# A change to a kernel

A Trainium2 kernel in raw Bass. Each change is traced through the code before it is run; then its result is given, and at the end why.

## The inputs

The reference program's inputs, by name, type and shape:

~~~text
x: float32 [2, 2048, 512]
cond_8: float32 [2, 8]
L0_cond_weight: float32 [8, 512, 512]
L0_cond_mask: float32 [512, 512]
L0_cond_bias: float32 [512]
L0_ffn_w_gate: float32 [2048, 512]
L0_ffn_w_up: float32 [2048, 512]
L0_ffn_w_down: float32 [512, 2048]
~~~

## The kernel

This version passes the check below. Parts that the changes do not touch are left out, as marked.

~~~python
from contextlib import ExitStack
import concourse.bass as bass
from concourse import mybir
F32 = mybir.dt.float32
BF16 = mybir.dt.bfloat16
F16 = mybir.dt.float16
ALU = mybir.AluOpType
ACT = mybir.ActivationFunctionType
AX = mybir.AxisListType
P = 128
BATCH, SEQ, HID, INNER, G = 2, 2048, 512, 2048, 8
TILES = BATCH * SEQ // P
HALF = TILES // BATCH
KH = HID // P
CH = INNER // 512
KI = INNER // P
PIECES = 4
T16 = P // G
BLOCKS = P // T16
EARLY = 6
FIRST = 3
XSLOTS = 8
COND_BANKS = 8
LATE = TILES - 2
AHEAD = 12
HSLOTS = 3
QSLOTS = 4
SUM_TILE = (8, 14, 21)
SUM_BANK = (10 % 8, 16 % 8, 23 % 8)
ROUND = 12582912.0
QMAX = 127.0
FLOOR = 1e-5
GATE, UP, MIX = 0, 2, 6
A, B, GA, GB, LAST = 4, 5, (0, 6), (1, 7), (6, 7)
GFIRST = 3
GROUPS = HALF - GFIRST
GSTEP = 2 * GFIRST
LATE_SLICES = {(0, 1): (0, 0), (0, 3): (0, 1), (1, 0): (0, 2), (1, 1): (0, 3), (1, 3): (1, 0), (2, 0): (1, 1),
               (2, 1): (1, 2), (2, 2): (1, 3)}
PAIRS = HALF - 1
NB = HID // 2
KB = KI // 2
QBUF = 4
LOOP = range(2, 7)
def build(nc, xT, x, y_col, wcond, mask, bias, w_gate, w_up, w_down, out):
    with ExitStack() as ctx:
        def sb(name, shape, dt):
            return ctx.enter_context(nc.sbuf_tensor(name, shape, dt))
        def sem(name):
            return ctx.enter_context(nc.semaphore(name))
        tern_gate = sb("tern_gate", [P, CH, KH, 512], F16)
        tern_up = sb("tern_up", [P, CH, KH, 512], F16)
        tern_down = sb("tern_down", [P, KI, HID], F16)
        mask_sb = tern_down[:, :, :].rearrange("p a n -> p (a n)").bitcast(F32).rearrange("p (b k n) -> p b k n", b=BATCH, k=KH)
        w_bot = sb("w_bot", [P, BATCH, KH, HID], F32)
        qT = sb("qT", [P, TILES, KH, P], F16)
        xT_sb = sb("xT_sb", [P, XSLOTS, KH, P], F32)
        wc = sb("wc", [P, KH, BLOCKS, HID], F32)
        raw_a = wc[:, 0:2].rearrange("p k g n -> p (k g n)").rearrange("p (a n) -> p a n", a=PIECES)
        raw_b = wc[:, 2:4].rearrange("p k g n -> p (k g n)").rearrange("p (a n) -> p a n", a=PIECES)
        low = wc[:, 0:2].rearrange("p k g n -> p (k g n)")
        combo = low[:, 0:4096].bitcast(F16).rearrange("p (i k n) -> p i k n", i=4, k=KB)
        q2T = low[:, 4096:8192].bitcast(F16).rearrange("p (b k n) -> p b k n", b=QBUF, k=KI)
        area = wc[:, 2:4].rearrange("p k g n -> p (k g n)")
        prod = area[:, 0:4096].rearrange("p (b n) -> p b n", b=2)
# ... lines 66 to 78 left out
        h_sb = sb("h_sb", [P, HSLOTS, HID], F32)
# ... lines 80 to 95 left out
        out_unit = sb("out_unit", [P, TILES], F32)
# ... lines 97 to 103 left out
        x_tail = q_sb[:, :].rearrange("p a n -> p (a n)").bitcast(F32).rearrange("p (b n) -> p b n", b=2)
        ps = ctx.enter_context(nc.psum_tensor("ps", [P, 8, 512], F32))
# ... lines 106 to 112 left out
        s_q2T = [sem(f"s_q2T{i}") for i in range(2)]
# ... lines 114 to 141 left out
        prod_ready = sem("prod_ready")
# ... lines 143 to 163 left out
        unit_done = sem("unit_done")
        s_xtail = sem("s_xtail")
        s_last = sem("s_last")
# ... lines 167 to 169 left out
        plain_psum = sem("plain_psum")
        last_ready = sem("last_ready")
# ... lines 172 to 180 left out
        def _(sp):
            def load_xT(t):
                if t >= XSLOTS:
                    sp.wait_ge(cond_psum, t - XSLOTS + 1)
                sp.dma_start(xT_sb[:, t % XSLOTS], xT[t]).then_inc(s_xT[t % XSLOTS], 16)
            def load_mask(b, k):
                sp.dma_start(mask_sb[:, b, k], mask[b, :, k]).then_inc(s_mask[b][k], 16)
            def load_wc(k):
                for i in range(4 if k > 0 else 0):
                    sp.dma_start(wc[:, k, 2 * i:2 * i + 2], wcond[k, :, 2 * i:2 * i + 2]).then_inc(s_wc[k][i], 16)
                load_mask(0, k)
            def load_raw(m, src, a):
                sp.dma_start(raws[m][:, a], src[a]).then_inc(s_raw[m][a], 16)
            def transpose_q(t):
                sp.wait_ge(q_ready, t + 1)
                sp.dma_start_transpose(qT[:, t], q_sb[:, t % QSLOTS]).then_inc(s_qT[t % QSLOTS], 16)
            sp.dma_start(y_sb[:, :], y_col).then_inc(s_small, 16)
            load_wc(0)
            for t in range(FIRST):
# ... lines 200 to 205 left out
            for t in range(EARLY, XSLOTS):
                load_xT(t)
            sp.dma_start(bias_sb[:, :], bias.partition_broadcast(P)).then_inc(s_bias, 16)
            for a in range(PIECES):
                if a % 2 == 0:
                    sp.wait_ge(mix_psum, 2 * (a // 2 + 1))
                load_raw(0, w_gate, a)
            for a in range(PIECES):
                if a % 2 == 0:
                    sp.wait_ge(mix_psum, 2 * (a // 2 + 3))
                if a == 0:
                    for t in range(XSLOTS, XSLOTS + 3):
# ... lines 218 to 223 left out
                load_raw(1, w_up, a)
            for t in range(LATE):
                if t + AHEAD < TILES:
                    load_xT(t + AHEAD)
                transpose_q(t)
                if t in (20, 21):
                    sp.dma_start(x_res[:, t - 20], x[t - 20]).then_inc(s_xres[t - 20], 16)
                if 9 <= t < 9 + PIECES:
                    sp.wait_ge(tern_done, t - 8)
                    load_raw(2, w_down, t - 9)
            def transpose_q2(t):
                if t >= QBUF:
                    sp.wait_ge(down_psum, 7 * ((t - QBUF) // 2 + 1))
                for half in range(2):
                    sp.wait_ge(q2_ready[half], t + 1)
                    sp.dma_start_transpose(q2T[:, t % QBUF, KB * half:KB * half + KB, :],
                                           q2[:, 1024 * half:1024 * half + 1024]).then_inc(s_q2T[half], 16)
            def store(t):
                par = t % 2
                sp.wait_ge(result_ready, t + 1)
                sp.dma_start(out[t], result[:, par]).then_inc(s_store[par], 16)
                if t + 2 < LATE:
                    sp.dma_start(x_res[:, par], x[t + 2]).then_inc(s_xres[par], 16)
            for s in range(1, TILES):
                if s == TILES - 1:
                    transpose_q2(s - 1)
                if s % 2 == 1 and s >= 5:
                    store(s - 5)
                    store(s - 4)
                if s < TILES - 1:
                    transpose_q2(s - 1)
                if s in (2, 3):
                    transpose_q(LATE + s - 2)
                if s == 4:
                    for q in range(QSLOTS):
                        sp.wait_ge(s_qT[q], 16 * (TILES // QSLOTS))
                    for i in range(2):
                        sp.dma_start(x_tail[:, i], x[LATE + i]).then_inc(s_xtail, 16)
            transpose_q2(TILES - 1)
            for t in (LATE - 2, LATE - 1):
                store(t)
            for i in range(2):
                sp.wait_ge(last_ready, i + 1)
                sp.dma_start(out[LATE + i], h_sb[:, i]).then_inc(s_last, 16)
            for par in range(2):
                sp.wait_ge(s_store[par], 16 * PAIRS)
            sp.wait_ge(s_last, 32)
        @block.gpsimd
        def _(pool):
            nc.gpsimd.memset(ident[:, :], 0.0).then_inc(ident_zero, 1)
            pool.wait_ge(ident_zero, 1)
            nc.gpsimd.affine_select(out=ident[:, :], in_=ident[:, :], compare_op=ALU.not_equal, fill=1.0, base=0,
                                    pattern=[[-1, P]], channel_multiplier=1).then_inc(ident_ready, 1)
            nc.gpsimd.memset(ones[:, :], 1.0).then_inc(ones_ready, 1)
            def combine_gate(q):
                b11, b12 = tern_gate[:, q, 0:2], tern_gate[:, q + 2, 0:2]
                b21, b22 = tern_gate[:, q, 2:4], tern_gate[:, q + 2, 2:4]
                combos, done = gcombo[q], gcombo_ready[q]
                pool.wait_ge(tern_done, PIECES)
                if q == 0:
                    pool.wait_ge(cond_psum, TILES)
                nc.gpsimd.tensor_tensor(combos[:, 0], b12, b11, ALU.subtract).then_inc(done, 1)
                nc.gpsimd.tensor_tensor(combos[:, 2], b22, b12, ALU.subtract).then_inc(done, 1)
                pool.wait_ge(done, 1)
                nc.gpsimd.tensor_tensor(combos[:, 1], b22, combos[:, 0], ALU.subtract).then_inc(done, 1)
                pool.wait_ge(done, 3)
                nc.gpsimd.tensor_tensor(combos[:, 3], b21, combos[:, 1], ALU.subtract).then_inc(done, 1)
            for m in range(3):
                pool.wait_ge(mean_step, 3 * (m + 1))
                for a in range(PIECES):
                    nc.gpsimd.tensor_scalar(raws[m][:, a], raws[m][:, a], w_inv[:, m:m + 1], ROUND, ALU.mult, ALU.add
                                            ).then_inc(scaled, 1)
            b11, b12 = tern_down[:, 0:KB, 0:NB], tern_down[:, 0:KB, NB:HID]
            b21, b22 = tern_down[:, KB:KI, 0:NB], tern_down[:, KB:KI, NB:HID]
            pool.wait_ge(tern_done, 3 * PIECES)
            nc.gpsimd.tensor_tensor(combo[:, 0], b12, b11, ALU.subtract).then_inc(combo_ready, 1)
# ... lines 300 to 305 left out
            def unit_of(t):
                pool.wait_ge(p_col, 3 * t + 1)
                nc.gpsimd.tensor_scalar(out_unit[:, t:t + 1], p_max[:, t % 2:t % 2 + 1], up_step[:, t:t + 1], w_mean[:, 2:3],
                                        ALU.mult, ALU.mult).then_inc(unit_done, 1)
            def finish_first(j):
                pool.wait_ge(c11_out, j + 1)
                pool.wait_ge(c12_out, j + 1)
                pool.wait_ge(s_xres[0], 16 * j + 16)
                nc.gpsimd.tensor_tensor(result[:, 0], result[:, 0], x_res[:, 0], ALU.add).then_inc(result_ready, 1)
            def scale_c22(j):
                pool.wait_ge(c22_done, j + 1)
                nc.gpsimd.tensor_scalar(result[:, 1, NB:HID], result[:, 1, NB:HID], out_unit[:, 2 * j + 1:2 * j + 2], 1.0,
                                        ALU.mult, ALU.mult).then_inc(c22_scaled, 1)
            def finish_second(j):
                pool.wait_ge(c21_out, j + 1)
                pool.wait_ge(c22_scaled, j + 1)
                pool.wait_ge(s_xres[1], 16 * j + 16)
                nc.gpsimd.tensor_tensor(result[:, 1], result[:, 1], x_res[:, 1], ALU.add).then_inc(result_ready, 1)
            def add_tiles(g, i):
                t0, t1, b = GSTEP + 2 * g, GSTEP + 2 * g + 1, g % 2
                a11, a12, a21, a22 = qT[:, t0, 0:2], qT[:, t0, 2:4], qT[:, t1, 0:2], qT[:, t1, 2:4]
                if i == 0:
                    if g == 0:
                        pool.wait_ge(cond_psum, TILES)
                        for q in range(QSLOTS):
                            pool.wait_ge(s_qT[q], 16 * ((LATE - 1 - q) // QSLOTS + 1))
                    if g == GROUPS - 1:
                        for q in range(QSLOTS):
# ... lines 334 to 364 left out
        def _(act):
            def abs_sum_piece(m, a):
                act.wait_ge(s_raw[m][a], 16)
                if m == 2 and a == 0:
                    act.wait_ge(w_bot0_ready, KH)
                    act.wait_ge(w_bot1_ready, KH)
                nc.scalar.activation(abs_out[m][:, a], raws[m][:, a], ACT.Abs, accum_out=abs_sum[:, m, a:a + 1]
                                     ).then_inc(abs_done, 1)
            def cond_round(t):
                slot, q = t % HSLOTS, t % QSLOTS
                act.wait_ge(h_col, 3 * t + 3)
                nc.scalar.activation(h_sb[:, slot], h_sb[:, slot], ACT.Copy, bias=ROUND, scale=h_inv[:, slot:slot + 1]
                                     ).then_inc(h_rounded, 1)
                act.wait_ge(h_rounded, t + 1)
                if t >= QSLOTS:
                    act.wait_ge(s_qT[q], 16 * (t // QSLOTS))
                nc.scalar.activation(q_sb[:, q], h_sb[:, slot], ACT.Copy, bias=-ROUND).then_inc(q_ready, 1)
            def unit_column(s):
                return gate_unit[:, s:s + 1]
            def silu_chunk(s, i):
                n = 4 * s + i
                act.wait_ge(gate_psum, n + 1)
                if s == 0 and i == 0:
                    act.wait_ge(units_ready, 4)
                if n >= 2:
                    act.wait_ge(prod_ready, n - 1)
                bank = (GATE, GATE + 1)[i % 2] if s < GSTEP - 1 else GB[i % 2]
                nc.scalar.activation(silu[:, n % 2], ps[:, bank], ACT.Silu, scale=unit_column(s)).then_inc(silu_ready, 1)
            def copy_gshared(g, q):
                act.wait_ge(group_psum[q], 7 * g + 1)
                if g > 0:
                    act.wait_ge(gc22_done[q], g)
                nc.scalar.activation(gshared[:, q], ps[:, GA[q]], ACT.Copy).then_inc(gshared_copied[q], 1)
            def copy_gseed(g, q):
                act.wait_ge(group_psum[q], 7 * g + 2)
                if g == 0:
                    act.wait_ge(silu_ready, 4 * GSTEP)
                nc.scalar.activation(ps[:, GB[q]], ps[:, GA[q]], ACT.Copy).then_inc(gseed_copied[q], 1)
            def silu_block(g, q, i):
                s = GSTEP + 2 * g
# ... lines 405 to 410 left out
                if g > 0 or i >= 2:
                    act.wait_ge(prod_ready, 4 * s + q + (-3, -1, 1, 3)[i])
                source = (ps[:, GB[q]], ps[:, GB[q]], ps[:, GA[q]], gc22[:, q])[i]
                nc.scalar.activation(gsilu[:, q, i % 2], source, ACT.Silu, scale=unit_column(s + i // 2)
                                     ).then_inc(gsilu_ready[q], 1)
            def round_tile(t, par):
                act.wait_ge(p_col, 3 * t + 3)
                nc.scalar.activation(prod[:, par], prod[:, par], ACT.Copy, bias=ROUND, scale=p_scale[:, par:par + 1]
                                     ).then_inc(p_rounded, 1)
            def convert(t, par, half):
                if t < TILES - 1:
                    act.wait_ge(p_rounded, t + 1)
                else:
                    act.wait_ge(last_rounded, half + 1)
                if t > 0:
                    act.wait_ge(s_q2T[half], 16 * t)
                nc.scalar.activation(q2[:, 1024 * half:1024 * half + 1024], prod[:, par, 1024 * half:1024 * half + 1024],
                                     ACT.Copy, bias=-ROUND).then_inc(q2_ready[half], 1)
            def copy_shared(j):
                act.wait_ge(down_psum, 7 * j + 1)
                if j > 0:
                    act.wait_ge(c22_done, j)
                nc.scalar.activation(shared, ps[:, A, 0:NB], ACT.Copy).then_inc(shared_copied, 1)
            def copy_seed(j):
                act.wait_ge(down_psum, 7 * j + 2)
                if j > 0:
                    act.wait_ge(c12_out, j)
                nc.scalar.activation(ps[:, B, 0:NB], ps[:, A, 0:NB], ACT.Copy).then_inc(seed_copied, 1)
            def scale_c11(j):
                act.wait_ge(down_psum, 7 * j + 3)
                act.wait_ge(unit_done, 2 * j + 1)
                if j > 0:
                    act.wait_ge(s_store[0], 16 * j)
                nc.scalar.activation(result[:, 0, 0:NB], ps[:, B, 0:NB], ACT.Copy, scale=out_unit[:, 2 * j:2 * j + 1]
                                     ).then_inc(c11_out, 1)
            def scale_c12(j):
                act.wait_ge(down_psum, 7 * j + 5)
                nc.scalar.activation(result[:, 0, NB:HID], ps[:, B, 0:NB], ACT.Copy, scale=out_unit[:, 2 * j:2 * j + 1]
                                     ).then_inc(c12_out, 1)
            def scale_c21(j):
                act.wait_ge(down_psum, 7 * j + 7)
                act.wait_ge(unit_done, 2 * j + 2)
                if j > 0:
                    act.wait_ge(s_store[1], 16 * j)
                nc.scalar.activation(result[:, 1, 0:NB], ps[:, A, 0:NB], ACT.Copy, scale=out_unit[:, 2 * j + 1:2 * j + 2]
                                     ).then_inc(c21_out, 1)
            def odd_step(s):
                j = (s - 3) // 2 if s >= 3 else None
                g = (s - GSTEP) // 2 if s >= GSTEP else None
                nxt = (s + 1 - GSTEP) // 2 if GSTEP - 1 <= s < TILES - 1 else None
                if g is not None:
                    for i in (2, 3):
                        for q in range(2):
                            silu_block(g, q, i)
                else:
                    silu_chunk(s, 0)
                    silu_chunk(s, 1)
                if s >= 5:
                    scale_c21(j - 1)
                if s == GSTEP - 1:
                    silu_chunk(s, 2)
                if nxt is not None:
                    for q in range(2):
                        copy_gshared(nxt, q)
                if s == GSTEP - 1:
                    silu_chunk(s, 3)
                round_tile(s - 1, 0)
                if s < GSTEP - 1:
                    silu_chunk(s, 2)
                if j is not None:
                    copy_shared(j)
                if nxt is not None:
                    for q in range(2):
                        copy_gseed(nxt, q)
                if s < GSTEP - 1:
                    convert(s - 1, 0, 0)
                    silu_chunk(s, 3)
                    convert(s - 1, 0, 1)
                    if j is not None:
                        copy_seed(j)
                else:
                    copy_seed(j)
                    convert(s - 1, 0, 0)
                if s == TILES - 1:
                    convert(s - 1, 0, 1)
                if s == 3:
                    cond_round(LATE + 1)
            def even_step(s):
                j = (s - 4) // 2 if s >= 4 else None
                g = (s - GSTEP) // 2 if s >= GSTEP else None
                if g is not None:
                    for q in range(2):
                        silu_block(g, q, 0)
                else:
                    silu_chunk(s, 0)
                    silu_chunk(s, 1)
                if s > 0:
                    round_tile(s - 1, 1)
                if j is not None:
                    scale_c11(j)
                if g is not None:
                    convert(s - 2, 0, 1)
                    for q in range(2):
                        silu_block(g, q, 1)
                else:
                    silu_chunk(s, 2)
                if s > 0:
                    convert(s - 1, 1, 0)
                if j is not None:
                    scale_c12(j)
                if s > 0:
                    convert(s - 1, 1, 1)
                if g is None:
                    silu_chunk(s, 3)
                if s == 2:
                    cond_round(LATE)
            for i in range(4):
                nc.scalar.dma_start(wc[:, 0, 2 * i:2 * i + 2], wcond[0, :, 2 * i:2 * i + 2]).then_inc(s_wc[0][i], 16)
# ... lines 529 to 552 left out
        def _(dve):
            def mix_weights():
                dve.wait_ge(ident_ready, 1)
                nc.vector.tensor_reduce(fold[:, :], ident[:, :].rearrange("p (g m) -> p m g", m=T16), AX.X, ALU.add
                                        ).then_inc(fold_ready, 1)
                nc.vector.tensor_reduce(half_on[:, :], ident[:, :].rearrange("p (c h m) -> p h c m", h=2, m=T16), AX.XY,
                                        ALU.add).then_inc(half_ready, 1)
                dve.wait_ge(s_small, 16)
                dve.wait_ge(fold_ready, 1)
                for i, b in enumerate((0, 1, 0)):
                    nc.vector.tensor_scalar(mix_w[:, T16 * i:T16 * i + T16], fold[:, :], y_sb[:, b:b + 1], None, ALU.mult
                                            ).then_inc(mix_w_ready, 1)
                dve.wait_ge(half_ready, 1)
            def merge_halves(k):
                for b in range(BATCH):
                    dve.wait_ge(mix_psum, 2 * k + 2)
                    dve.wait_ge(half_copied, 2 * k + b + 1)
                    nc.vector.scalar_tensor_tensor(out=w_bot[:, b, k], in0=ps[:, MIX + 1], scalar=half_on[:, 1 - b:2 - b],
                                                   in1=w_bot[:, b, k], op0=ALU.mult, op1=ALU.add).then_inc(half_merged, 1)
                    if b == 0:
                        apply_mask(0, k, w_bot0_ready)
            def apply_mask(b, k, done):
                dve.wait_ge(half_merged, 2 * k + b + 1)
                dve.wait_ge(s_mask[b][k], 16)
                nc.vector.tensor_tensor(w_bot[:, b, k], w_bot[:, b, k], mask_sb[:, b, k], ALU.mult).then_inc(done, 1)
            def weight_mean(m):
                dve.wait_ge(abs_all_done, m + 1)
                nc.vector.tensor_reduce(w_mean[:, 3:4], ps[:, SUM_BANK[m], 0:PIECES], AX.X, ALU.add).then_inc(mean_step, 1)
                dve.wait_ge(mean_step, 3 * m + 1)
                nc.vector.tensor_scalar(w_mean[:, m:m + 1], w_mean[:, 3:4], 1.0 / (HID * INNER), FLOOR, ALU.mult, ALU.max
                                        ).then_inc(mean_step, 1)
                dve.wait_ge(mean_step, 3 * m + 2)
                nc.vector.reciprocal(w_inv[:, m:m + 1], w_mean[:, m:m + 1]).then_inc(mean_step, 1)
            def ternary_piece(m, a):
                n = PIECES * m + a
                dve.wait_ge(scaled, PIECES * (m + 1))
                nc.vector.tensor_scalar(terns[m][:, a], raws[m][:, a], -ROUND, 1.0, ALU.add, ALU.min).then_inc(clipped, 1)
                dve.wait_ge(clipped, n + 1)
                nc.vector.tensor_scalar(terns[m][:, a], terns[m][:, a], -1.0, None, ALU.max).then_inc(tern_done, 1)
            def cond_tile(t):
                slot = t % HSLOTS
                dve.wait_ge(cond_psum, t + 1)
                if t >= HSLOTS:
                    dve.wait_ge(q_ready, t - HSLOTS + 1)
                nc.vector.tensor_tensor(h_sb[:, slot], ps[:, t % COND_BANKS], bias_sb[:, :], ALU.add).then_inc(h_ready, 1)
                dve.wait_ge(h_ready, t + 1)
                nc.vector.tensor_reduce(h_max[:, slot:slot + 1], h_sb[:, slot], AX.X, ALU.max, apply_absolute_value=True
# ... lines 600 to 604 left out
                nc.vector.reciprocal(h_inv[:, slot:slot + 1], h_unit[:, t:t + 1]).then_inc(h_col, 1)
            def units(half):
                cut = slice(HALF * half, HALF * half + HALF)
                dve.wait_ge(mean_step, 6)
                dve.wait_ge(h_col, 3 * HALF * (half + 1))
                nc.vector.tensor_scalar(gate_unit[:, cut], h_unit[:, cut], w_mean[:, 0:1], None, ALU.mult
                                        ).then_inc(units_ready, 1)
                nc.vector.tensor_scalar(up_step[:, cut], h_unit[:, cut], w_mean[:, 1:2], 1.0 / QMAX, ALU.mult, ALU.mult
                                        ).then_inc(units_ready, 1)
                dve.wait_ge(units_ready, 4 * half + 2)
                nc.vector.reciprocal(step_inv[:, cut], up_step[:, cut]).then_inc(units_ready, 1)
                dve.wait_ge(units_ready, 4 * half + 3)
                nc.vector.tensor_scalar(p_floor[:, cut], step_inv[:, cut], FLOOR / QMAX, None, ALU.mult
                                        ).then_inc(units_ready, 1)
            def column(tensor, s):
                return tensor[:, s:s + 1] if isinstance(s, int) else tensor[:, bass.ds(s, 1)]
            def add_blocks(j, i, b0, b1):
                first = isinstance(j, int) and j == 0
                a11, a12 = q2T[:, b0, 0:KB], q2T[:, b0, KB:KI]
                a21, a22 = q2T[:, b1, 0:KB], q2T[:, b1, KB:KI]
                if i == 0:
                    for half in range(2):
                        dve.wait_ge(s_q2T[half], 32 * j + 32)
                if not first:
                    dve.wait_ge(down_psum, 7 * j - (6, 3, 1, 2)[i])
                if i in (1, 3):
                    dve.wait_ge(sum_ready, 4 * j + (0, 1, 0, 2)[i])
                in0, in1, op = ((a21, a22, ALU.add), (qsum[:, 0], a11, ALU.subtract), (a11, a21, ALU.subtract),
                                (a12, qsum[:, 1], ALU.subtract))[i]
                nc.vector.tensor_tensor(qsum[:, i], in0, in1, op).then_inc(sum_ready, 1)
            def sum_seed(j):
                dve.wait_ge(down_psum, 7 * j + 4)
                dve.wait_ge(shared_copied, j + 1)
                dve.wait_ge(c11_out, j + 1)
                nc.vector.tensor_tensor(ps[:, B, 0:NB], ps[:, A, 0:NB], shared, ALU.add).then_inc(seed_summed, 1)
            def sum_c22(j):
                first = isinstance(j, int) and j == 0
                dve.wait_ge(down_psum, 7 * j + 6)
                if not first:
                    dve.wait_ge(s_store[1], 16 * j)
                nc.vector.tensor_tensor(result[:, 1, NB:HID], ps[:, A, 0:NB], shared, ALU.add).then_inc(c22_done, 1)
            def finish_last(i):
                dve.wait_ge(plain_psum, 1 + i)
                dve.wait_ge(s_xtail, 32)
                dve.wait_ge(unit_done, TILES)
                nc.vector.scalar_tensor_tensor(out=h_sb[:, i], in0=ps[:, LAST[i]], scalar=column(out_unit, LATE + i),
                                               in1=x_tail[:, i], op0=ALU.mult, op1=ALU.add).then_inc(last_ready, 1)
            def product(s, par, i, g=None):
                if g is None:
                    dve.wait_ge(silu_ready, 4 * s + i + 1)
                    source = silu[:, i % 2]
                else:
                    dve.wait_ge(gsilu_ready[i % 2], 4 * g + 2 * par + i // 2 + 1)
                    source = gsilu[:, i % 2, i // 2]
                dve.wait_ge(up_psum, 4 * s + i + 1)
                if i % 2 == 0 and not (isinstance(s, int) and s < 2):
                    dve.wait_ge(q2_ready[i // 2], s - 1)
                nc.vector.tensor_tensor(prod[:, par, 512 * i:512 * i + 512], ps[:, UP + i % 2], source, ALU.mult
                                        ).then_inc(prod_ready, 1)
            def sum_gseed(g, q):
                dve.wait_ge(group_psum[q], 7 * g + 4)
                dve.wait_ge(gshared_copied[q], g + 1)
                dve.wait_ge(gsilu_ready[q], 4 * g + 1)
                nc.vector.tensor_tensor(ps[:, GB[q]], ps[:, GA[q]], gshared[:, q], ALU.add).then_inc(gseed_summed[q], 1)
            def sum_gc22(g, q):
                first = isinstance(g, int) and g == 0
                dve.wait_ge(group_psum[q], 7 * g + 5)
                if not first:
                    dve.wait_ge(gsilu_ready[q], 4 * g)
                nc.vector.tensor_tensor(gc22[:, q], ps[:, GA[q]], gshared[:, q], ALU.add).then_inc(gc22_done[q], 1)
            def largest(s, par, i, lo, hi):
                dve.wait_ge(prod_ready, 4 * s + hi)
                nc.vector.tensor_reduce(p_part[:, par, i:i + 1], prod[:, par, 512 * lo:512 * hi], AX.X, ALU.max,
                                        apply_absolute_value=True).then_inc(part_ready, 1)
            def step(s, par, late=None, j=None, b0=0, g=None):
# ... lines 680 to 715 left out
            def round_last():
                dve.wait_ge(p_col, 3 * TILES)
                for half in range(2):
                    cut = prod[:, 1, 1024 * half:1024 * half + 1024]
                    nc.vector.tensor_scalar(cut, cut, p_scale[:, 1:2], ROUND, ALU.mult, ALU.add).then_inc(last_rounded, 1)
            mix_weights()
            for k in range(KH):
# ... lines 723 to 733 left out
                if t in mean_after:
                    weight_mean(mean_after[t])
                if t == HALF - 1:
                    units(0)
            step(0, 0)
            step(1, 1)
            step(2, 0, LATE)
            step(3, 1, LATE + 1, j=0, b0=0)
            units(1)
            dve.wait_ge(units_ready, 8)
            for s in range(4, 4 * LOOP[0]):
                step(s, s % 2, j=(s - 4 + s % 2) // 2, b0=(s - 4 + s % 2) % QBUF,
                     g=(s - GSTEP) // 2 if s >= GSTEP else None)
            with dve.Fori(LOOP[0], LOOP[-1] + 1, 1) as u:
                step(4 * u, 0, j=2 * u - 2, b0=0, g=2 * u - GFIRST)
                step(4 * u + 1, 1, j=2 * u - 1, b0=2, g=2 * u - GFIRST)
                step(4 * u + 2, 0, j=2 * u - 1, b0=2, g=2 * u + 1 - GFIRST)
                step(4 * u + 3, 1, j=2 * u, b0=0, g=2 * u + 1 - GFIRST)
            for s in range(4 * LOOP[-1] + 4, TILES):
                step(s, s % 2, j=(s - 4 + s % 2) // 2, b0=(s - 4 + s % 2) % QBUF, g=(s - GSTEP) // 2)
            round_last()
            sum_seed(PAIRS - 1)
            add_blocks(PAIRS - 1, 2, (LATE - 2) % QBUF, (LATE - 1) % QBUF)
            sum_c22(PAIRS - 1)
            for i in range(2):
                finish_last(i)
        @block.tensor
        def _(pe):
            def cond_products(t, ks):
                for k in ks:
                    ins = nc.tensor.matmul(ps[:, t % COND_BANKS], xT_sb[:, t % XSLOTS, k], w_bot[:, t // HALF, k],
                                           start=(k == 0), stop=(k == KH - 1))
                    if k == KH - 1:
                        ins.then_inc(cond_psum, 1)
            def mix_products(k):
                if k > 0:
                    pe.wait_ge(half_copied, 2 * k)
                    pe.wait_ge(half_merged, 2 * k)
                for half in range(2):
                    for c in range(4):
                        if half == 0:
                            pe.wait_ge(s_wc[k][c], 16)
                        ins = nc.tensor.matmul(ps[32 * c:32 * c + 32, MIX + half], mix_w[:, T16 * half:T16 * half + 32],
                                               wc[:, k, 2 * c + half], start=True, stop=True)
                    ins.then_inc(mix_psum, 1)
            def early_products(k, tiles):
                pe.wait_ge(w_bot0_ready, k + 1)
                for t in tiles:
                    if k == 0:
                        pe.wait_ge(s_xT[t], 16)
                    cond_products(t, [k])
            def tile_of(t, k):
                return qT[:, t, k] if isinstance(t, int) else qT[:, bass.ds(t, 1), k].rearrange("p a n -> p (a n)")
            def gate_chunk(s, i):
                if not (s == 0 and i < 2):
                    pe.wait_ge(silu_ready, 4 * s + i - 1)
                bank = GATE + i % 2
# ... lines 791 to 796 left out
                for k in range(KH):
                    ins = nc.tensor.matmul(ps[:, bank], tile_of(s, k), tern_gate[:, i, k], start=(k == 0), stop=(k == KH - 1))
                ins.then_inc(gate_psum, 1)
            def up_chunk(s, i):
                if not (isinstance(s, int) and s == 0 and i < 2):
                    pe.wait_ge(prod_ready, 4 * s + i - 1)
                for k in range(KH):
                    ins = nc.tensor.matmul(ps[:, UP + i % 2], tile_of(s, k), tern_up[:, i, k], start=(k == 0), stop=(k == KH - 1))
                ins.then_inc(up_psum, 1)
            def chunk(s, i):
                gate_chunk(s, i)
                up_chunk(s, i)
            def group_product(g, q, i, t0, b):
# ... lines 810 to 828 left out
                for k in range(2):
# ... lines 830 to 836 left out
                    ins = nc.tensor.matmul(ps[:, bank], tile, weight, start=(i < 2 and k == 0), stop=(k == 1),
                                           skip_group_check=(i >= 2))
                ins.then_inc(group_psum[q], 1)
            def down_product(j, i, b0, b1):
                first = isinstance(j, int) and j == 0
                if i == 0 and not first:
                    pe.wait_ge(c21_out, j)
                if i == 1:
                    pe.wait_ge(shared_copied, j + 1)
                if i == 2:
                    pe.wait_ge(seed_copied, j + 1)
                if i == 4:
                    pe.wait_ge(seed_summed, j + 1)
                if i == 6:
                    pe.wait_ge(c22_done, j + 1)
                if i in (1, 2):
                    pe.wait_ge(s_q2T[i - 1], 32 * j + 16)
                if i == 6:
                    pe.wait_ge(s_q2T[1], 32 * j + 32)
                if i in (0, 3, 4, 5):
                    pe.wait_ge(sum_ready, 4 * j + (1, 0, 0, 2, 3, 4)[i])
                bank = (A, A, B, A, B, A, A)[i]
                for k in range(KB):
                    tile, weight = ((qsum[:, 0, k], combo[:, 0, k]), (q2T[:, b0, k], tern_down[:, k, 0:NB]),
                                    (q2T[:, b0, KB + k], tern_down[:, KB + k, 0:NB]), (qsum[:, 1, k], combo[:, 1, k]),
                                    (qsum[:, 3, k], tern_down[:, KB + k, NB:HID]), (qsum[:, 2, k], combo[:, 2, k]),
                                    (q2T[:, b1, KB + k], combo[:, 3, k]))[i]
                    ins = nc.tensor.matmul(ps[:, bank, 0:NB], tile, weight, start=(i < 2 and k == 0), stop=(k == KB - 1),
                                           skip_group_check=(i >= 2))
                ins.then_inc(down_psum, 1)
            def down_plain(t, half):
                pe.wait_ge(s_q2T[half], 16 * t + 16)
                for k in range(KB * half, KB * half + KB):
                    ins = nc.tensor.matmul(ps[:, LAST[t - LATE]], q2T[:, t % QBUF, k], tern_down[:, k], start=(k == 0),
                                           stop=(k == KI - 1))
                if half == 1:
                    ins.then_inc(plain_psum, 1)
            pe.wait_ge(mix_w_ready, 3)
            mix_products(0)
            early_products(0, range(FIRST))
            for k in range(1, KH):
                mix_products(k)
                early_products(k - 1, range(FIRST, EARLY))
                early_products(k, range(FIRST))
            early_products(KH - 1, range(FIRST, EARLY))
            def abs_total(m):
                if m == 0:
                    pe.wait_ge(ones_ready, 1)
                pe.wait_ge(h_ready, SUM_TILE[m] + 2 - COND_BANKS + 1)
                pe.wait_ge(abs_done, PIECES * (m + 1))
                nc.tensor.matmul(ps[:, SUM_BANK[m], 0:PIECES], ones[:, :], abs_sum[:, m], start=True, stop=True
                                 ).then_inc(abs_all_done, 1)
            for t in range(EARLY, LATE):
                if t in SUM_TILE:
                    abs_total(SUM_TILE.index(t))
                pe.wait_ge(s_xT[t % XSLOTS], 16 * (t // XSLOTS + 1))
                if t == MIX:
                    pe.wait_ge(half_copied, 2 * KH)
                elif t == MIX + 1:
                    pe.wait_ge(half_merged, 2 * KH)
                else:
                    pe.wait_ge(h_ready, t - COND_BANKS + 1)
                if t == HALF:
# ... lines 900 to 904 left out
            for s in range(3):
                if s < 2:
                    pe.wait_ge(s_qT[s], 16)
                else:
                    for q in range(QSLOTS):
                        pe.wait_ge(s_qT[q], 16 * ((LATE - 1 - q) // QSLOTS + 1))
                for c in range(CH):
                    if s == 0:
                        pe.wait_ge(tern_done, PIECES + c + 1)
                        if c < 2:
                            pe.wait_ge(h_ready, LATE - 3 + c)
                    chunk(s, c)
                    if (s, c) in LATE_SLICES:
# ... lines 918 to 921 left out
                        cond_products(t, [k])
            pe.wait_ge(h_ready, LATE)
            def step(s, odd, j, b0, g, gb):
                first = isinstance(j, int) and j == 0
                for i in range(CH):
# ... lines 927 to 938 left out
                    if odd:
# ... lines 940 to 943 left out
                        if i >= 1 and g is not None:
                            for q in range(2):
                                group_product(g + 1, q, i - 1, s + 1, 1 - gb)
                    else:
                        down_product(j, i + 2, b0, b0 + 1)
                        if g is not None:
                            for n in ((3,), (4, 5), (), (6,))[i]:
                                for q in range(2):
                                    group_product(g, q, n, s, gb)
            pe.wait_ge(combo_ready, 4)
            step(3, 1, 0, 0, None, 0)
            for s in range(4, 4 * LOOP[0]):
                g = (s - GSTEP) // 2
                step(s, s % 2, (s - 4 + s % 2) // 2, (s - 4 + s % 2) % QBUF, g if s >= GSTEP - 1 else None, g % 2)
            with pe.Fori(LOOP[0], LOOP[-1] + 1, 1) as u:
                step(4 * u, 0, 2 * u - 2, 0, 2 * u - GFIRST, GFIRST % 2)
                step(4 * u + 1, 1, 2 * u - 1, 2, 2 * u - GFIRST, GFIRST % 2)
                step(4 * u + 2, 0, 2 * u - 1, 2, 2 * u + 1 - GFIRST, 1 - GFIRST % 2)
                step(4 * u + 3, 1, 2 * u, 0, 2 * u + 1 - GFIRST, 1 - GFIRST % 2)
            for q in range(QSLOTS):
                pe.wait_ge(s_qT[q], 16 * (TILES // QSLOTS))
            for s in range(4 * LOOP[-1] + 4, TILES):
                g = (s - GSTEP) // 2
                step(s, s % 2, (s - 4 + s % 2) // 2, (s - 4 + s % 2) % QBUF, g if s < TILES - 1 else None, g % 2)
            b0 = (LATE - 2) % QBUF
            down_product(PAIRS - 1, 2, b0, b0 + 1)
            down_product(PAIRS - 1, 3, b0, b0 + 1)
            for half in range(2):
                down_plain(LATE, half)
            down_product(PAIRS - 1, 4, b0, b0 + 1)
            down_product(PAIRS - 1, 5, b0, b0 + 1)
            down_plain(LATE + 1, 0)
            down_product(PAIRS - 1, 6, b0, b0 + 1)
            down_plain(LATE + 1, 1)
def kernel(x, cond_8, L0_cond_weight, L0_cond_mask, L0_cond_bias, L0_ffn_w_gate, L0_ffn_w_up, L0_ffn_w_down):
    import numpy as np
    import concourse.bacc as bacc
    from concourse.bass_utils import run_bass_kernel_spmd
    def a(v):
        return np.ascontiguousarray(v)
    x = np.asarray(x)
    tiles = x.reshape(TILES, P, HID)
    swap = np.arange(P) ^ T16
    xT = tiles.reshape(TILES, P, KH, P).transpose(0, 3, 2, 1)
    xT = np.concatenate([xT[:HALF], xT[HALF:][:, swap]])
    mask = np.asarray(L0_cond_mask).reshape(HID, KH, P).transpose(2, 1, 0)
    arrays = {
        "xT": a(xT),
        "x": a(tiles),
        "y_col": a(np.repeat(np.asarray(cond_8).T, T16, axis=0)),
        "wcond": a(np.asarray(L0_cond_weight).reshape(G, HID, KH, BLOCKS, T16).transpose(2, 0, 4, 3, 1).reshape(KH, P, BLOCKS, HID)),
        "mask": a(np.stack([mask, mask[swap]])),
        "bias": a(np.asarray(L0_cond_bias)),
        "w_gate": a(np.asarray(L0_ffn_w_gate).reshape(CH, 512, KH, P).transpose(0, 3, 2, 1).reshape(PIECES, P, 2048)),
        "w_up": a(np.asarray(L0_ffn_w_up).reshape(CH, 512, KH, P).transpose(0, 3, 2, 1).reshape(PIECES, P, 2048)),
        "w_down": a(np.asarray(L0_ffn_w_down).reshape(HID, PIECES, 4, P).transpose(1, 3, 2, 0).reshape(PIECES, P, 2048)),
    }
    nc = bacc.Bacc("TRN2", target_bir_lowering=False, num_devices=1)
    aps = {n: nc.dram_tensor(n, v.shape, mybir.dt.from_np(v.dtype), kind="ExternalInput").ap() for n, v in arrays.items()}
    out = nc.dram_tensor("out", (TILES, P, HID), F32, kind="ExternalOutput").ap()
    build(nc, *aps.values(), out)
    r = run_bass_kernel_spmd(nc, [arrays], core_ids=[0])
    return r.results[0]["out"].reshape(BATCH, SEQ, HID)
~~~

## The check

Each version is built for the chip and then run in the instruction-level simulator with its race detector on. The run must end, and the outputs must be finite and agree with the reference within bounds. A version can fail by a data race, a semaphore race, a deadlock, NaN or inf, wrong values, a read of memory that it has not written, or a refusal by the build. The simulator fills memory that was never written with NaN and refuses most reads of bytes that still belong to an earlier tile. The race detector takes semaphore waits and drains, with what follows from them, as order. Queue order serves between TensorE's matmuls and transposes, except in the row-tile case below; on another engine it does not order a compute instruction's write after an earlier compute instruction's read, whatever the distance. It also counts as data races, when nothing orders them, two engines on one PSUM bank and 32-partition quadrant, reads included; two matmuls from different row tiles of one tiling mode into one bank and quadrant; and two Pool instructions in which different Q7 cores both read or both write the same 16 partitions, the cores being counted from each operand's start partition. A wait on an engine's compute instruction covers its earlier compute instructions. Most reads of SBUF or PSUM bytes last written under another tensor's name are refused, padding included.

## Change 1, to the kernel above

~~~diff
--- before.py
+++ after.py
@@ -31,7 +31,7 @@
 QMAX = 127.0
 FLOOR = 1e-5
 GATE, UP, MIX = 0, 2, 6
-A, B, GA, GB, LAST = 4, 5, (0, 6), (1, 7), (6, 7)
+A, B, GA, GB, LAST = 4, 5, (0, 6), (1, 7), (6, 7, UP)
 GFIRST = 3
 GROUPS = HALF - GFIRST
 GSTEP = 2 * GFIRST
@@ -245,10 +245,10 @@
                 if t + 2 < LATE:
                     sp.dma_start(x_res[:, par], x[t + 2]).then_inc(s_xres[par], 16)
             for s in range(1, TILES):
-                if s == TILES - 1:
-                    transpose_q2(s - 1)
                 if s % 2 == 1 and s >= 5:
                     store(s - 5)
+                    if s == TILES - 1:
+                        transpose_q2(s - 1)
                     store(s - 4)
                 if s < TILES - 1:
                     transpose_q2(s - 1)
@@ -262,12 +262,15 @@
             transpose_q2(TILES - 1)
             for t in (LATE - 2, LATE - 1):
                 store(t)
-            for i in range(2):
-                sp.wait_ge(last_ready, i + 1)
-                sp.dma_start(out[LATE + i], h_sb[:, i]).then_inc(s_last, 16)
+            sp.wait_ge(last_ready, 1)
+            sp.dma_start(out[LATE], h_sb[:, 0]).then_inc(s_last, 16)
+            for half in range(2):
+                cut = slice(NB * half, NB * half + NB)
+                sp.wait_ge(last_ready, 2 + half)
+                sp.dma_start(out[LATE + 1][:, cut], h_sb[:, 1, cut]).then_inc(s_last, 16)
             for par in range(2):
                 sp.wait_ge(s_store[par], 16 * PAIRS)
-            sp.wait_ge(s_last, 32)
+            sp.wait_ge(s_last, 48)
         @block.gpsimd
         def _(pool):
             nc.gpsimd.memset(ident[:, :], 0.0).then_inc(ident_zero, 1)
@@ -489,10 +492,10 @@
                     if j is not None:
                         copy_seed(j)
                 else:
+                    if s == TILES - 1:
+                        convert(s - 1, 0, 0)
                     copy_seed(j)
-                    convert(s - 1, 0, 0)
-                if s == TILES - 1:
-                    convert(s - 1, 0, 1)
+                    convert(s - 1, 0, int(s == TILES - 1))
                 if s == 3:
                     cond_round(LATE + 1)
             def even_step(s):
@@ -643,12 +646,14 @@
                 if not first:
                     dve.wait_ge(s_store[1], 16 * j)
                 nc.vector.tensor_tensor(result[:, 1, NB:HID], ps[:, A, 0:NB], shared, ALU.add).then_inc(c22_done, 1)
-            def finish_last(i):
-                dve.wait_ge(plain_psum, 1 + i)
+            def finish_last(i, c=None):
+                lo, hi = (0, HID) if c is None else (NB * c, NB * c + NB)
+                bank = LAST[0] if c is None else LAST[1 + c]
+                dve.wait_ge(plain_psum, 1 if c is None else 2 + c)
                 dve.wait_ge(s_xtail, 32)
                 dve.wait_ge(unit_done, TILES)
-                nc.vector.scalar_tensor_tensor(out=h_sb[:, i], in0=ps[:, LAST[i]], scalar=column(out_unit, LATE + i),
-                                               in1=x_tail[:, i], op0=ALU.mult, op1=ALU.add).then_inc(last_ready, 1)
+                nc.vector.scalar_tensor_tensor(out=h_sb[:, i, lo:hi], in0=ps[:, bank, 0:hi - lo], scalar=column(out_unit, LATE + i),
+                                               in1=x_tail[:, i, lo:hi], op0=ALU.mult, op1=ALU.add).then_inc(last_ready, 1)
             def product(s, par, i, g=None):
                 if g is None:
                     dve.wait_ge(silu_ready, 4 * s + i + 1)
@@ -755,8 +760,9 @@
             sum_seed(PAIRS - 1)
             add_blocks(PAIRS - 1, 2, (LATE - 2) % QBUF, (LATE - 1) % QBUF)
             sum_c22(PAIRS - 1)
-            for i in range(2):
-                finish_last(i)
+            finish_last(0)
+            for c in range(2):
+                finish_last(1, c)
         @block.tensor
         def _(pe):
             def cond_products(t, ks):
@@ -867,8 +873,17 @@
             def down_plain(t, half):
                 pe.wait_ge(s_q2T[half], 16 * t + 16)
                 for k in range(KB * half, KB * half + KB):
-                    ins = nc.tensor.matmul(ps[:, LAST[t - LATE]], q2T[:, t % QBUF, k], tern_down[:, k], start=(k == 0),
+                    ins = nc.tensor.matmul(ps[:, LAST[0]], q2T[:, t % QBUF, k], tern_down[:, k], start=(k == 0),
                                            stop=(k == KI - 1))
+                if half == 1:
+                    ins.then_inc(plain_psum, 1)
+            def down_cut(t, half, c):
+                pe.wait_ge(s_q2T[half], 16 * t + 16)
+                if half == 0 and c == 0:
+                    pe.wait_ge(prod_ready, 4 * TILES)
+                for k in range(KB * half, KB * half + KB):
+                    ins = nc.tensor.matmul(ps[:, LAST[1 + c], 0:NB], q2T[:, t % QBUF, k],
+                                           tern_down[:, k, NB * c:NB * c + NB], start=(k == 0), stop=(k == KI - 1))
                 if half == 1:
                     ins.then_inc(plain_psum, 1)
             pe.wait_ge(mix_w_ready, 3)
@@ -972,9 +987,11 @@
                 down_plain(LATE, half)
             down_product(PAIRS - 1, 4, b0, b0 + 1)
             down_product(PAIRS - 1, 5, b0, b0 + 1)
-            down_plain(LATE + 1, 0)
+            for c in range(2):
+                down_cut(LATE + 1, 0, c)
             down_product(PAIRS - 1, 6, b0, b0 + 1)
-            down_plain(LATE + 1, 1)
+            for c in range(2):
+                down_cut(LATE + 1, 1, c)
 def kernel(x, cond_8, L0_cond_weight, L0_cond_mask, L0_cond_bias, L0_ffn_w_gate, L0_ffn_w_up, L0_ffn_w_down):
     import numpy as np
     import concourse.bacc as bacc
~~~

### Trace

1. Hunks in order.
- `LAST` gains a third entry, UP = 2, so it names PSUM banks 6, 7 and 2.
- SP: at s = 31, `transpose_q2(30)` moves from before `store(26)` to between `store(26)` and `store(27)`.
- SP tail: three output DMAs (tile 30 whole, tile 31 in two 256-column halves) on `last_ready` 1, 2, 3. The final `s_last` wait is 48.
- ACT `odd_step`: at s = 31, `convert(30, 0, 0)` goes ahead of `copy_seed(14)`.
- DVE `finish_last` gains `c`; it touches bank 6, 7 or 2, `h_sb`, `x_tail` and `plain_psum`. It is called three times.
- PE: `down_plain` uses `LAST[0]`; new `down_cut` writes banks 7 and 2, columns 0:256, with a `prod_ready` wait. The tail calls change to match.

2. SP order at s = 31: can `store(26)` block something it needs? It waits `result_ready` ≥ 27, which is `finish_first(13)` on Pool: `c11_out` 14, `c12_out` 14 and `s_xres[0]` ≥ 224. ACT makes c11 and c12 of pair 13 in `even_step(30)`, where j = 13. The load of x[26] was issued with `store(24)` at s = 29. Tile 30's transpose feeds none of these. Pair 13 uses tiles 26 and 27, and pair 14's sums wait for `s_q2T` ≥ 32*14+32 = 480, which is tiles 0 to 29. The first consumer of tile 30 is `down_plain(LATE, half)`, after PE's step loop. Part of Pool's order is left out, but the printed Pool waits name nothing from transpose 30. No cycle shows.

3. Does `transpose_q2(30)` wait for something behind it on SP? It needs `down_psum` ≥ 7*((30-4)//2+1) = 98, meaning pair 13 complete. Product 6 of pair 13 needs `c22_done` 14, and `sum_c22(13)` needs `s_store[1]` ≥ 208, which is the 13 odd stores through tile 25. The last of those was issued at s = 29. It also needs `q2_ready` 31 on both halves, from ACT's step 31. In that step, `scale_c21(13)` needs the same 208. `scale_c11(14)` needs `s_store[0]` ≥ 224, met by `store(26)`, now earlier. Then `store(27)` waits for `finish_second(13)`, whose inputs come from earlier work. `transpose_q2(31)` also needs 98. The chain ends.

4. Buffers under the moved SP lines. `store(26)` also loads x[28] into `x_res[:, 0]`; its `result_ready` 27 wait covers the read by `finish_first(13)`. Slot 2 of `q2T` held tile 26. Its readers are pair 13's products and block sums; `down_psum` 98 covers the products, and these waited on `sum_ready`. The Trainium skill's DMA page says queue placement does not order DMAs; nothing here relies on that, since each reuse has a completion wait.

5. ACT reorder. At s = 31, `convert(30,0,0)` needs `p_rounded` ≥ 31, from `round_tile(30, 0)` earlier in the same call, and `s_q2T[0]` ≥ 480, which is transpose 29, issued by SP at s = 30 ahead of the new order. It writes q2[0:1024], whose last reader was that transpose. Then come `copy_seed(14)` and `convert(30,0,int(True))`, which is half 1. For other odd s ≥ 5, `int(False)` gives half 0 after the seed, as formerly; half 1 is in `even_step`. Each half is converted once, so `q2_ready` keeps its counts.

6. Does anyone use `q2_ready[0]` = 31 as proof that `copy_seed(14)` has finished? Its waiter is the transpose of half 0, and then `down_plain(30, 0)`. The latter writes bank 6, not banks A or B. PE's product 2 of pair 14 has its own wait, `pe.wait_ge(seed_copied, j + 1)`. DVE's `sum_seed(14)` waits for `down_psum` 102, behind that product. Closed.

7. Bank 6, `down_plain(30)`. Its former users are GA[1]: group silus, seed copies and sums. The wait `s_q2T[half]` ≥ 496 follows ACT's convert of tile 30, which still comes after all `silu_block` calls of step 31. The DVE sums feed silus and products of tile 30 or 31; `sum_gc22` reading bank 6 makes gc22, the source of silu block 3. That block is issued at the head of `odd_step(31)`. Lines of `silu_block` are left out, so its exact wait on gc22 is not shown. The bank and the distance are unchanged for tile 30.

8. Bank 7, `down_cut(31, half, 0)`. Readers were GB[1]: silu blocks 0 and 1; the seed work writes it. PE waits `s_q2T[0]` ≥ 512, later than step 7's 496. It also waits `prod_ready` ≥ 128, so every silu that fed a product is done. Closed.

9. Bank 2, the new place. Who touches it late? `up_chunk(31, 0)` and `(31, 2)` write it; `product(31, 1, 0)` and `(31, 1, 2)` read it on DVE. No late ACT function names bank 2: silus use 0, 1, 7 and gc22, while `copy_shared` and `copy_seed` use 4 and 5. SUM_BANK[0] = 2 belongs to the early conditioning phase.
The guard is `pe.wait_ge(prod_ready, 4 * TILES)`. `prod_ready` rises once per `product`, four per tile; `largest` waits up to 4*s+4, which for s = 31 is 128. So 128 is reachable and is the final value, and it covers both readers. It stands before c = 0, half 0; PE runs c = 1 afterwards, so the single wait covers it.

10. Can that wait deadlock? PE has already passed product 4 of pair 14, which needed `sum_seed(14)`, issued by DVE after step(31) and `round_last`. So all 128 products precede it on DVE. The `s_q2T[0]` ≥ 512 wait needs `transpose_q2(31)`, covered in step 3. It does not need product 6 of pair 14, which PE issues later. ACT's tail is left out, but this position of the wait matches the old `down_plain(31, 0)`.

11. Accumulation flags. For each c, half 0 runs k = 0..7 with start at k = 0, and half 1 runs k = 8..15 with stop at 15. Between them are the other cut, in another bank, and product 6 into bank 4. The Trainium skill's PSUM page says the start flag clears the bits of its own 2 KiB bank only, so neither sum is broken. Each output is 256 fp32, within a bank, and `tern_down[:, k, NB*c:NB*c+NB]` gives columns 0:256 or 256:512 of the 512.

12. `plain_psum` takes 1 from tile 30, 2 from cut 0 and 3 from cut 1, always on the last matmul of half 1. `finish_last(0)` waits 1 and reads bank 6, columns 0:512. `finish_last(1, 0)` waits 2 and reads bank 7; `finish_last(1, 1)` waits 3 and reads bank 2. While DVE reads bank 7, PE may write bank 2, a different bank. While it reads 6, PE writes 7, 2 or 4. No conflict.

13. Operands of `scalar_tensor_tensor`: one PSUM tensor, one SBUF tensor `x_tail[:, 1, lo:hi]`, a column of `out_unit`, and an SBUF output; all widths agree at 512 or 256. `x_tail` and `out_unit` keep their waits, 32 on `s_xtail` and TILES on `unit_done`.

14. Output. SP waits `last_ready` 1, 2, 3, matching DVE's order. The DMA of `h_sb[:, 1, 0:256]` can overlap DVE's write of 256:512, which are disjoint bytes. The two halves of out[31] are disjoint. Three DMAs add 48 and the only wait on `s_last` asks for all 48, so no partial count is used.

15. Forecast: no fault was met. The riskiest new access is cut 1 of tile 31 into the up bank 2 against DVE's product reads, closed by `pe.wait_ge(prod_ready, 4 * TILES)`. The remaining doubt lies in the left-out order on Pool and ACT's tail. The version should pass.

Verdict before the run: it passes the check (chance of passing: 91 in 100).

### Result

The version passed the check. It also gave the right result on a Trainium2 chip.

## Why change 1 passed

A near version failed with a data race:

~~~text
PsumBankConflict: PSUM bank conflict (core 0): DVE READ(ps) and the earlier PE WRITE(ps) both use PSUM bank 7, partitions 0-31, and nothing orders them: the earlier instruction is PE instruction #2015 and engine DVE is only synchronized with PE instructions through #2007.
Prior Instruction I-4977 :  PE Matmult out=[dt.float32@ps_set+3840:[[4096, 128], [1, 256]]] in=[dt.float16@tern_down_set+7936:[[8192, 128], [1, 256]], dt.float16@wc_set+16256:[[32768, 128], [1, 128]]] start_tensor_calc=False stop_tensor_calc=True tile_size=(128, 128) tile_position=(0, 0)  update:S[plain_psum]++1
[cut]
~~~

From that version to this one:

~~~diff
--- before.py
+++ after.py
@@ -32,5 +32,5 @@
 FLOOR = 1e-5
 GATE, UP, MIX = 0, 2, 6
-A, B, GA, GB, LAST = 4, 5, (0, 6), (1, 7), (6, 7)
+A, B, GA, GB, LAST = 4, 5, (0, 6), (1, 7), (6, 7, UP)
 GFIRST = 3
 GROUPS = HALF - GFIRST
@@ -647,9 +647,11 @@
                     dve.wait_ge(s_store[1], 16 * j)
                 nc.vector.tensor_tensor(result[:, 1, NB:HID], ps[:, A, 0:NB], shared, ALU.add).then_inc(c22_done, 1)
-            def finish_last(i, lo, hi):
-                dve.wait_ge(plain_psum, 1 if i == 0 else 2 + lo // NB)
+            def finish_last(i, c=None):
+                lo, hi = (0, HID) if c is None else (NB * c, NB * c + NB)
+                bank = LAST[0] if c is None else LAST[1 + c]
+                dve.wait_ge(plain_psum, 1 if c is None else 2 + c)
                 dve.wait_ge(s_xtail, 32)
                 dve.wait_ge(unit_done, TILES)
-                nc.vector.scalar_tensor_tensor(out=h_sb[:, i, lo:hi], in0=ps[:, LAST[i], lo:hi], scalar=column(out_unit, LATE + i),
+                nc.vector.scalar_tensor_tensor(out=h_sb[:, i, lo:hi], in0=ps[:, bank, 0:hi - lo], scalar=column(out_unit, LATE + i),
                                                in1=x_tail[:, i, lo:hi], op0=ALU.mult, op1=ALU.add).then_inc(last_ready, 1)
             def product(s, par, i, g=None):
@@ -759,7 +761,7 @@
             add_blocks(PAIRS - 1, 2, (LATE - 2) % QBUF, (LATE - 1) % QBUF)
             sum_c22(PAIRS - 1)
-            finish_last(0, 0, HID)
-            for half in range(2):
-                finish_last(1, NB * half, NB * half + NB)
+            finish_last(0)
+            for c in range(2):
+                finish_last(1, c)
         @block.tensor
         def _(pe):
@@ -871,12 +873,18 @@
             def down_plain(t, half):
                 pe.wait_ge(s_q2T[half], 16 * t + 16)
-                cuts = [slice(0, NB), slice(NB, HID)] if t == TILES - 1 and half == 1 else [slice(0, HID)]
-                for cut in cuts:
-                    for k in range(KB * half, KB * half + KB):
-                        ins = nc.tensor.matmul(ps[:, LAST[t - LATE], cut], q2T[:, t % QBUF, k], tern_down[:, k, cut],
-                                               start=(k == 0), stop=(k == KI - 1 or t == TILES - 1 and (k == KB - 1 or cut.start == NB)),
-                                               skip_group_check=(len(cuts) > 1))
-                    if half == 1:
-                        ins.then_inc(plain_psum, 1)
+                for k in range(KB * half, KB * half + KB):
+                    ins = nc.tensor.matmul(ps[:, LAST[0]], q2T[:, t % QBUF, k], tern_down[:, k], start=(k == 0),
+                                           stop=(k == KI - 1))
+                if half == 1:
+                    ins.then_inc(plain_psum, 1)
+            def down_cut(t, half, c):
+                pe.wait_ge(s_q2T[half], 16 * t + 16)
+                if half == 0 and c == 0:
+                    pe.wait_ge(prod_ready, 4 * TILES)
+                for k in range(KB * half, KB * half + KB):
+                    ins = nc.tensor.matmul(ps[:, LAST[1 + c], 0:NB], q2T[:, t % QBUF, k],
+                                           tern_down[:, k, NB * c:NB * c + NB], start=(k == 0), stop=(k == KI - 1))
+                if half == 1:
+                    ins.then_inc(plain_psum, 1)
             pe.wait_ge(mix_w_ready, 3)
             mix_products(0)
@@ -980,7 +988,9 @@
             down_product(PAIRS - 1, 4, b0, b0 + 1)
             down_product(PAIRS - 1, 5, b0, b0 + 1)
-            down_plain(LATE + 1, 0)
+            for c in range(2):
+                down_cut(LATE + 1, 0, c)
             down_product(PAIRS - 1, 6, b0, b0 + 1)
-            down_plain(LATE + 1, 1)
+            for c in range(2):
+                down_cut(LATE + 1, 1, c)
 def kernel(x, cond_8, L0_cond_weight, L0_cond_mask, L0_cond_bias, L0_ffn_w_gate, L0_ffn_w_up, L0_ffn_w_down):
     import numpy as np
~~~

The place easiest to break is the drain of tile 31 by column halves: DVE reads the first half while PE still works on the second. `LAST` becomes `(6, 7, UP)`, and `down_cut` writes `ps[:, LAST[1 + c], 0:NB]`, so cut 0 lies in bank 7 and cut 1 in bank 2. `finish_last(1, 0)` waits `plain_psum` 2 and reads bank 7 after cut 0's last matmul; PE then writes only bank 2.

The near version kept both halves in `ps[:, LAST[t - LATE], cut]`, bank 7. Its message names a DVE read and PE's write at `ps_set+3840`, 256 columns into bank 7, with `update:S[plain_psum]++1`: the second half's last matmul. DVE was synchronized only through #2007, eight instructions before #2015, which fits a wait on the first half's end; the read is therefore likely `finish_last(1, 0, NB)`. Disjoint columns do not help. The rule, in the check and the Trainium skill's PSUM page, goes by bank and quadrant.

Bank 2 brings its own risk: DVE's `product` reads of `ps[:, UP + i % 2]`. `pe.wait_ge(prod_ready, 4 * TILES)`, 128, stands before the first cut and covers them all. It is not the only order there: product 4 of pair 14, earlier on PE, waits for `sum_seed(14)`, which DVE issues after every product. No run shows the version without that wait.

The trace in hindsight. The forecast was right. Steps 9 and 12 decided it: the `prod_ready` wait at 128 guards bank 2, and reads of 6, 7 and 2 meet PE writes only in other banks. Recounted, 98, 102, 480, 496, 512 and 48 hold.
Step 4 is false in "covers the products, and these waited on `sum_ready`": products 1, 2 and 6 wait on `s_q2T`, not `sum_ready`; products 0, 3, 4 and 5 wait on `sum_ready` up to 4*13+4 = 56, which covers the block sums, so its conclusion stands.
Step 9 is false in "silus use 0, 1, 7 and gc22": `silu_block` with i = 2 and q = 1 reads `ps[:, GA[1]]`, bank 6, as step 7 has it; its conclusion that no late ACT function names bank 2 stands.
Steps 7 and 10 leaned on left-out lines of `silu_block` and ACT's tail; the result settles both doubts for the simulator, and step 2's about Pool's order.

To carry over. When a PSUM result is split so that one engine drains the first part while TensorE writes the second, check that the parts lie in different banks or quadrants, not merely different columns, and that the last reads and writes of a borrowed bank by other engines are waited for before its first new write.
